# A change to a kernel

A Trainium2 kernel in raw Bass. Each change is traced through the code before it is run; then its result is given, and at the end why.

## The inputs

From the reference program:

~~~python
kernel_name = 'mk_adj_resnorm_d4_adj_r2_ae16e1'
~~~

The reference program's inputs, by name, type and shape:

~~~text
x: float32 [16, 512, 128]
adj: float32 [512, 512]
L0_gnn_alpha_train: float32 [512]
L0_gnn_w: float32 [128, 128]
L0_gnn_d: float32 [128]
L0_gnn_fc_in_w: float32 [128, 128]
L0_gnn_fc_in_b: float32 [128]
L1_gnn_W1: float32 [256, 128]
L1_gnn_b1: float32 [256]
L1_gnn_g1: float32 [256]
L1_gnn_be1: float32 [256]
L1_gnn_W2: float32 [128, 256]
L1_gnn_b2: float32 [128]
L1_gnn_g2: float32 [128]
L1_gnn_be2: float32 [128]
L2_gnn_W: float32 [128, 384]
L3_gnn_W: float32 [128, 128]
L3_gnn_a: float32 [256, 1]
~~~

## The kernel

This version passes the check below. Parts that the changes do not touch are left out, as marked.

~~~python
from contextlib import ExitStack
from math import factorial
import concourse.bass as bass
from concourse import mybir
F32 = mybir.dt.float32
F32R = mybir.dt.float32r
BF16 = mybir.dt.bfloat16
ALU = mybir.AluOpType
ACT = mybir.ActivationFunctionType
AX = mybir.AxisListType
P = 128
B, N, D = 16, 512, 128
# ... lines 13 to 21 left out
def after(b, per, k=None):
    return (b + CREDIT) * per + (per if k is None else k)
def hold(eng, gate):
    eng.sem_inc(gate, 1)
# ... lines 26 to 33 left out
def setup_constants(nc, ctx, m, ins, bank):
    def sb(name, shape, dt=F32):
        return ctx.enter_context(nc.sbuf_tensor(name, shape, dt))
    m.X = sb("X", [P, B, NT, D])
# ... lines 38 to 44 left out
def pairs(eng, steps, depth, step):
# ... lines 46 to 50 left out
    with eng.Fori(lead // 2, steps // 2) as r:
# ... lines 52 to 55 left out
def tile_of(X, b, t):
    return X[:, bass.ds(b, 1), t].rearrange("p a d -> p (a d)")
def batch_of(X, b):
    return X[:, bass.ds(b, 1)].rearrange("p a t d -> p (a t) d")
def batch_flat(X, b):
    return X[:, bass.ds(b, 1)].rearrange("p a t d -> p (a t d)")
class Norm:
    def __init__(self, nc, ctx, m, name):
# ... lines 64 to 70 left out
        self.s_stats, self.s_aggr, self.s_eps, self.s_rstd, self.s_x = (
            ctx.enter_context(nc.semaphore(f"{name}_{x}")) for x in ("stats", "aggr", "eps", "rstd", "x"))
# ... lines 73 to 75 left out
    def credit_apply(self, eng, per=1):
        eng.sem_inc(self.s_x, 4 * CREDIT * per)
# ... lines 78 to 115 left out
    def apply(self, eng, i, parity, r, out):
        eng.wait_ge(self.s_rstd, i + 1)
        hold(eng, self.gate)
        for k in range(4):
            eng.tensor_scalar(out(k), r[:, k], self.aggr[parity][:, k, 0:1], self.rstd[parity][:, k:k + 1],
                              ALU.subtract, ALU.mult).then_inc(self.s_x, 1)
def layer0(nc, m, ins, bank, L1):
    GB = 2
    groups = B // GB
    with ExitStack() as own:
# ... lines 126 to 223 left out
        def order(text):
            items = []
            for word in text.split():
                what, k = (word[:2], int(word[2:])) if word[0] in "#" else (word, sum(w == word for w, _ in items))
                items.append((what, k))
            return items
# ... lines 230 to 247 left out
        def order_of(s, engine):
            if not isinstance(s, int):
                return ORDER
            return {0: FIRST[engine], 1: SECOND[engine], groups: LAST[engine], groups + 1: LATE[engine]}.get(s, ORDER)
# ... lines 252 to 262 left out
        def _(sp):
# ... lines 264 to 267 left out
            for b in range(0, B, 4):
                sp.dma_start(m.X[:, b:b + 4].rearrange("p b t d -> p (b t) d"),
                             ins["x"][b:b + 4].rearrange("b (t p) d -> p (b t) d", p=P)).then_inc(x_in, 16)
            sp.wait_ge(x_in, 16 * (B // 4))
            with sp.Fori(1, groups) as g:
                for bb in range(GB):
# ... lines 274 to 278 left out
                    sp.dma_start(Xf[bb][:], batch_of(m.X, b)).then_inc(x_st[bb], 16)
            sp.wait_ge(g_ps, after(B - 1, NT))
            sp.dma_start(L1.w1[:], ins["L1_gnn_W1"].rearrange("(c p) d -> p c d", p=P)).then_inc(la_w_in, 16)
            sp.dma_start(flat(L1.w2[:]), ins["L1_gnn_W2"]).then_inc(la_w_in, 16)
            with nc.allow_non_contiguous_dma(reason="a few hundred words once"):
                for k, n in enumerate(("b1", "g1", "be1")):
# ... lines 285 to 298 left out
        def _(act):
# ... lines 300 to 325 left out
            def step(s, par, alive, nth):
                for what, k in order_of(s, "ACT"):
# ... lines 328 to 352 left out
                    elif what == "#B":
# ... lines 354 to 356 left out
                    elif what == "#Q":
                        for n, (dst, (_, src)) in enumerate(zip((Pf[:, 0:4], Pf[:, 4:8], Pf[:, 8:9]), Q_BANKS)):
                            act.wait_ge(t_Q, n + 1)
                            act.activation(flat(dst), src, ACT.Copy, scale=40320.0).then_inc(c_Q, 1)
                    elif what == "#C":
                        for n, (dst, (_, src)) in enumerate(zip((cB[:, 0:4], cB[:, 4:8], cB[:, 8:9]), C_BANKS)):
# ... lines 363 to 377 left out
                    elif what == "#x":
                        act.wait_ge(g_ps, after(B - 1, NT))
                        act.copy(flat(Xa[k][0][:]), batch_flat(m.X, k)).then_inc(la_x_hi, 1)
# ... lines 381 to 390 left out
            def aggregate_step(s, par, alive, nth):
                if alive[0] and not (isinstance(s, int) and s < 2):
# ... lines 393 to 395 left out
                    act.copy(flat(Xa[par][0][:]), batch_flat(m.X, s)).then_inc(la_x_hi, 1)
# ... lines 397 to 409 left out
            pairs(act, B, 3, aggregate_step)
        @block.gpsimd
        def _(pool):
# ... lines 413 to 434 left out
            def step(s, par, alive, nth):
                if isinstance(s, int) and s == 0:
# ... lines 437 to 445 left out
                if isinstance(s, int) and s == groups:
# ... lines 447 to 456 left out
        def _(dve):
# ... lines 458 to 494 left out
            def batch_low(b, par):
                dve.wait_ge(la_x_hi, after(b, 1))
                dve.tensor_tensor(flat(Xa[par][1][:]), batch_flat(m.X, b), flat(Xa[par][0][:].bitcast(F32)),
# ... lines 498 to 502 left out
            def step(s, par, alive, nth):
                for what, k in order_of(s, "DVE"):
# ... lines 505 to 534 left out
                    elif what in "nN":
                        u = "nN".index(what)
# ... lines 537 to 540 left out
                    elif what in "aA":
                        u = "aA".index(what)
                        b = s - STAGE[what]
                        norm.apply(dve, (b + CREDIT) * 2 + u, u, four(u),
                                   lambda n: tile_of(m.X, b * GB + n % GB, 2 * u + n // GB))
# ... lines 546 to 551 left out
                    elif what == "#R":
# ... lines 553 to 650 left out
            def aggregate_step(s, par, alive, nth):
                early = isinstance(s, int) and s < 3
# ... lines 653 to 662 left out
            pairs(dve, B, 5, aggregate_step)
        @block.tensor
        def _(pe):
# ... lines 666 to 688 left out
            def step(s, par, alive, nth):
                for what, k in order_of(s, "PE"):
                    if what in STAGE and not alive[STAGE[what]]:
                        continue
                    if what == "y":
# ... lines 694 to 700 left out
                        else:
                            pe.wait_ge(x_lo, after(b, 1))
                            if i == 2 and isinstance(s, int) and s == 0:
# ... lines 704 to 706 left out
                            for q in range(NT):
                                if k == 1 and isinstance(s, int) and s == 0:
# ... lines 709 to 712 left out
                    elif what == "g":
# ... lines 714 to 717 left out
                        if k == 0 and isinstance(s, int) and s == 0:
# ... lines 719 to 724 left out
                    elif what == "p":
                        t = k % NT
                        if k == 0 and isinstance(s, int) and s == 1:
# ... lines 728 to 734 left out
                    elif what == "#R" and k == 1:
                        pe.wait_ge(c_wT, 2)
                        pe.matmul(bank[7][:, 0:D], wTs[:], wT[:], start=True, stop=True).then_inc(t_R, 1)
                    elif what == "#R":
# ... lines 739 to 770 left out
                    elif what == "#w":
                        pe.wait_ge(la_w_in, 2 * 16)
                        pe.wait_ge(g_sb, after(B - 1, NT))
# ... lines 774 to 782 left out
            def aggregate_step(s, par, alive, nth):
                if alive[1]:
                    b = s - 1
                    if isinstance(s, int) and s == 1:
# ... lines 787 to 793 left out
                if alive[2]:
                    b = s - 2
                    if isinstance(s, int) and s == 2:
# ... lines 797 to 803 left out
            pairs(pe, B, 4, aggregate_step)
# ... lines 805 to 810 left out
class Layer1:
    def __init__(self, nc, m):
        self.first = nc.sbuf_base
        self.at = nc.sbuf_base
        def at(name, shape, dt=F32):
# ... lines 816 to 818 left out
            t = nc.alloc_sbuf_tensor_at(name, shape, dt, offset=self.at)
            self.at += -(-words * (2 if dt == BF16 else 4) // 32) * 32
            return t
        self.Hb = at("Hb", [P, CH, B, N])
        self.W2T = at("W2T", [P, CH, P])
        self.par1 = at("par1", [P, 3, CH])
        self.par2 = at("par2", [P, 3, 1])
        self.st1 = at("st1", [P, CH, B, 6])
        self.st2 = at("st2", [P, 1, B, 6])
        self.aff1 = at("aff1", [P, 2, CH])
        self.kept = self.at
        self.Xr = [[at(f"Xa{k}{h}", [P, NT, D], F32R) for h in range(2)] for k in range(2)]
        self.agT = [[at(f"agT{k}{h}", [P, N], F32R) for h in range(2)] for k in range(2)]
        self.W1T = [at(f"W1T{h}", [P, CH, P], F32R) for h in range(2)]
        self.w1 = at("w1", [P, CH, D])
        self.w2 = at("w2", [P, CH, P])
        self.wf = at("wf", [P, CH, P])
        self.at = 170304
        m.Wr = [at(f"Wr{h}", [P, 2 * D], F32R) for h in range(2)]
        m.O = at("O", [P, B, N])
        m.qk_st = at("qk_st", [P, 2, H, N], F32R)
        self.at = 221952
        m.W2 = at("W", [P, 3 * D])
        m.mask_q = at("mask_q", [P, NT, N], BF16)
        m.ones_hd = at("ones_hd", [P, HD])
        m.aff2 = at("aff2", [P, 2, 1])
# ... lines 845 to 850 left out
def batch_norm_affine(nc, m, name, st, par, aff, channels):
    with ExitStack() as own:
# ... lines 853 to 860 left out
        def _(dve):
# ... lines 862 to 870 left out
        def _(pool):
# ... lines 872 to 875 left out
def layer1_second(nc, m, bank, W2T, par2, Hb, aff1, O, st2):
    with ExitStack() as own:
# ... lines 878 to 882 left out
        def _(act):
# ... lines 884 to 889 left out
            pairs(act, B, 1, step)
        @block.vector
        def _(dve):
            dve.sem_inc(o_sb, CREDIT)
            def step(s, par, alive, nth):
                if alive[0]:
                    dve.wait_ge(o_ps, after(s, 1))
                    dve.tensor_scalar(O[:, bass.ds(s, 1)].rearrange("p a n -> p (a n)"), bank[par][:],
                                      par2[:, 0, 0:1], None, ALU.add).then_inc(o_sb, 1)
                if alive[1]:
                    b = s - 1
                    dve.wait_ge(o_sb, after(b, 1))
                    dve.bn_stats(st2[:, 0, bass.ds(b, 1)].rearrange("p a n -> p (a n)"),
                                 O[:, bass.ds(b, 1)].rearrange("p a n -> p (a n)")).then_inc(o_st, 1)
            pairs(dve, B, 2, step)
        @block.tensor
        def _(pe):
            pe.sem_inc(o_ps, CREDIT)
            def step(s, par, alive, nth):
                pe.wait_ge(o_sb, after(s - 2, 1))
                for c in range(CH):
                    pe.wait_ge(relu, after(s, CH, c + 1))
                    last = pe.matmul(bank[par][:], W2T[:, c], hf[par][:, c], start=(c == 0), stop=(c == CH - 1))
                last.then_inc(o_ps, 1)
            pairs(pe, B, 1, step)
def staged(text):
    return [(word.split(":")[0], int(word.split(":")[1])) for word in text.split()]
def layer2(nc, m, ins, bank, wide):
    SCALE = float(HD) ** -0.5
    TILES = H * NT
    EXPS = H * 2
    with ExitStack() as own:
        def sb(name, shape, dt=F32):
            return own.enter_context(nc.sbuf_tensor(name, shape, dt))
        def sem(name):
            return own.enter_context(nc.semaphore(name))
        W, Wr, ones, qk_st, mask_q = m.W2, m.Wr, m.ones_hd, m.qk_st, m.mask_q
        Xf = [sb(f"Xb{k}", [P, NT, D]) for k in range(2)]
        xT = [sb(f"xT{k}", [P, N]) for k in range(2)]
        xTr = [sb(f"xT_{h}", [P, N], F32R) for h in ("hi", "lo")]
        qkT = [sb(f"qkT{k}", [P, 4, N], F32R) for k in range(2)]
        Q_LO, Q_HI, K_HI, K_LO = range(4)
        q_st, k_st = qk_st[:, 0], qk_st[:, 1]
        v = [sb(f"v{k}", [P, NT, D]) for k in range(2)]
        junk = [sb(f"junk{k}", [P, N], BF16) for k in range(2)]
        mx = [sb(f"mx{k}", [P, TILES]) for k in range(2)]
        neg_row = [sb(f"neg_row{k}", [2 * NT, P], F32R) for k in range(2)]
        late = [sb(f"prob{h}", [P, NT, N]) for h in (2, 3)]
        prob = [[nc.alloc_sbuf_tensor_at(f"prob0{h}", [P, NT, N], F32, offset=m.ah_at + h * NT * N * 4)
                 for h in range(2)] + late,
                [sb(f"prob1{h}", [P, NT, N]) for h in range(2)] + late]
        half_sum = [sb(f"half_sum{h}", [P, 2, N]) for h in range(H)]
        oT = sb("oT", [P, N])
        denT = sb("denT", [P, N])
        rec = sb("rec", [P, NT, H, 1])
        r = sb("rb", [P, NT, D])
        on = sb("on", [P, N])
        norm1 = Norm(nc, own, m, "n1")
        norm = Norm(nc, own, m, "n2")
        bn = sem("bn_applied"); b_ps = sem("bn_turned"); res1 = sem("residual1")
        x_f = sem("x_in_place")
        x_ps = sem("x_turned"); x_hi = sem("xT_high"); x_c = sem("xT_out"); x_lo = sem("xT_low")
        q_ps = sem("q_in_psum"); q_hi = sem("q_high"); q_lo = sem("q_low")
        k_ps = sem("k_in_psum"); k_hi = sem("k_high"); k_lo = sem("k_low")
        v_ps = sem("v_in_psum"); v_c = sem("v_out")
        stacked = [sem(f"stacked{h}") for h in range(H)]
        s_ps = sem("scores"); s_mx = sem("row_max")
        n_ps = [sem(f"max_turned{p}") for p in range(2)]
        n_row = [sem(f"neg_row_out{p}") for p in range(2)]
        row_in = [sem(f"row_in{h}") for h in range(H)]
        t_ps = sem("scores_t"); t_exp = sem("exp_done"); h_sum = sem("half_sums")
        dn = sem("denominators"); av = sem("values")
        o_c = sem("outT_out"); d_c = sem("denominatorT_out")
        o_ps = sem("out_turned"); d_ps = sem("denominator_turned")
        rcp = sem("reciprocal"); o_n = sem("out_divided"); o_r = sem("residual")
        gate = sem("gate")
        STACKED = 3 * 16
        block = own.enter_context(nc.Block())
        PE_ORDER = staged("t0:3 s0:2 m:3 D0:4 D1:4 V0:4 V1:4 s1:2 t1:3 s2:2 V2:4 V3:4 s3:2 x:1 t2:3 s4:2 n:2 d:4 o:4 "
                          "s5:2 T:0 q:1 t3:3 s6:2 k:1 v:2 s7:2")
        ACT_ORDER = staged("kh:2 E0:3 mr:3 N:0 E1:3 Y:1 e:4 E2:3 E3:3 y:5 f:4 xh:1 xc:1 nr:2 E4:3 E5:3 qh:1 E6:3 E7:3 vc:2")
# ... lines 971 to 976 stand in the diff
            return {"x": (x_c, after(b, 1)), "q": (q_lo, after(b, 1)), "k": (k_lo, after(b, 1)),
# ... lines 978 to 987 stand in the diff
        @block.sync
        def _(sp):
            for h in range(H):
                sp.sem_inc(row_in[h], CREDIT * 16)
                sp.sem_inc(stacked[h], CREDIT * STACKED)
            def transfer(name, b, bp, s, alive):
                h = int(name[2])
                sp.wait_ge(t_ps, after(b - 1, H, h + 1))
                hold(sp, gate)
                if name[0] == "d":
                    sp.wait_ge(n_row[h // 2], after(b, 1))
                    hold(sp, gate)
                    sp.dma_start(q_st[3 * HD:3 * HD + 1, h].bitcast(F32).rearrange("a (t p) -> a t p", p=P),
                                 neg_row[h // 2][h % 2 * NT:h % 2 * NT + NT].bitcast(F32)).then_inc(row_in[h], 16)
                else:
                    sp.wait_ge(q_lo, after(b, 1))
                    hold(sp, gate)
                    sp.wait_ge(k_lo, after(b, 1))
                    hold(sp, gate)
                    for g, (q, k) in enumerate(((Q_HI, K_HI), (Q_HI, K_LO), (Q_LO, K_HI))):
                        sp.dma_start(qk_st[g * HD:(g + 1) * HD, :, h].bitcast(F32),
                                     qkT[bp][h * HD:(h + 1) * HD, q:k + 1:k - q].bitcast(F32)).then_inc(stacked[h], 16)
            run(sp, SP_ORDER, transfer)
        @block.gpsimd
        def _(pool):
            for s in (x_f, x_lo, o_r):
                pool.sem_inc(s, CREDIT)
            pool.sem_inc(h_sum, CREDIT * H)
            for n in (norm1, norm):
                n.credit_pool(pool)
            def work(name, b, bp, s, alive):
                if name == "g1":
                    norm1.root_and_shift(pool, b + CREDIT, bp)
                elif name == "g2":
                    norm.root_and_shift(pool, b + CREDIT, bp)
                elif name == "X":
                    pool.wait_ge(norm1.s_x, after(b, 4))
                    hold(pool, gate)
                    pool.tensor_copy(batch_flat(m.X, b), flat(Xf[bp][:])).then_inc(x_f, 1)
                elif name == "xl":
                    pool.wait_ge(x_c, after(b, 1))
                    pool.wait_ge(k_ps, after(b - 1, 1))
                    pool.tensor_tensor(xTr[1][:], xT[bp][:], xTr[0][:].bitcast(F32), ALU.subtract).then_inc(x_lo, 1)
                elif name[0] == "S":
                    h = int(name[1])
                    pool.wait_ge(t_exp, after(b, EXPS, 2 * h + 2))
                    pool.wait_ge(dn, after(b - 1, 2))
                    pool.tensor_tensor(flat(half_sum[h][:]), flat(prob[bp][h][:, 0:2]), flat(prob[bp][h][:, 2:4]),
                                       ALU.add).then_inc(h_sum, 1)
                elif name == "r":
                    pool.wait_ge(o_n, after(b, 1))
# ... lines 1039 to 1045 stand in the diff
                act.sem_inc(s, CREDIT)
            act.sem_inc(t_exp, CREDIT * EXPS)
            for n in (norm1, norm):
                n.credit_apply(act)
            def projections_free(b):
                for h in range(H):
                    act.wait_ge(stacked[h], after(b - 2, STACKED))
                act.wait_ge(s_ps, after(b - 2, TILES))
            def work(name, b, bp, s, alive):
                if name == "N":
                    act.wait_ge(b_ps, after(b - 1, 1))
                    hold(act, gate)
                    act.activation(on[:], m.O[:, bass.ds(b, 1)].rearrange("p a n -> p (a n)"), ACT.Identity,
                                   scale=m.aff2[:, 0, 0:1], bias=m.aff2[:, 1, 0:1]).then_inc(bn, 1)
                elif name == "Y":
                    norm1.apply_act(act, b + CREDIT, bp, Xf[bp], lambda k: Xf[bp][:, k])
                elif name == "y":
                    norm.apply_act(act, b + CREDIT, bp, r, lambda k: tile_of(m.X, b, k))
                elif name == "xh":
                    act.wait_ge(x_ps, after(b, 1))
                    act.wait_ge(k_ps, after(b - 1, 1))
                    act.copy(xTr[0][:], ring["x"][:]).then_inc(x_hi, 1)
                elif name == "xc":
                    act.wait_ge(x_ps, after(b, 1))
                    act.wait_ge(v_ps, after(b - 2, 1))
                    act.copy(xT[bp][:], ring["x"][:]).then_inc(x_c, 1)
                elif name == "qh":
                    projections_free(b)
                    act.wait_ge(q_ps, after(b, 1))
                    act.copy(qkT[bp][:, Q_HI], ring["q"][:]).then_inc(q_hi, 1)
                elif name == "kh":
                    projections_free(b)
                    act.wait_ge(k_ps, after(b, 1))
                    act.copy(qkT[bp][:, K_HI], ring["k"][:]).then_inc(k_hi, 1)
                elif name == "vc":
                    act.wait_ge(v_ps, after(b, 1))
                    act.wait_ge(av, after(b - 2, NT))
                    act.copy(flat(v[bp][:]), ring["v"][:]).then_inc(v_c, 1)
                elif name[0] == "E":
                    k = int(name[1])
                    h, half = divmod(k, 2)
                    act.wait_ge(t_ps, after(b, H, h + 1))
                    if k == 0:
                        act.wait_ge(av, after(b - 2, NT))
                        act.wait_ge(h_sum, after(b - 2, H))
                    if k == 4:
                        act.wait_ge(av, after(b - 1, NT))
                        act.wait_ge(h_sum, after(b - 1, H))
                    act.activation(flat(prob[bp][h][:, 2 * half:2 * half + 2]), wide[half][:], ACT.Exp,
                                   scale=SCALE).then_inc(t_exp, 1)
                elif name in ("nr", "mr"):
                    p = "nm".index(name[0])
                    act.wait_ge(n_ps[p], after(b, 1))
                    for h in (2 * p, 2 * p + 1):
                        act.wait_ge(row_in[h], after(b - 1, 16))
                    act.activation(neg_row[p][:], ring[name[0]][0:2 * NT, 0:P], ACT.Copy, scale=-1.0).then_inc(n_row[p], 1)
                elif name == "e":
                    act.wait_ge(dn, after(b, 2))
                    act.wait_ge(d_ps, after(b - 1, 1))
                    act.copy(denT[:], ring["D0"][:]).then_inc(d_c, 1)
                elif name == "f":
                    act.wait_ge(av, after(b, NT))
                    act.wait_ge(o_ps, after(b - 1, 1))
                    act.copy(oT[:], ring["V0"][:]).then_inc(o_c, 1)
            run(act, ACT_ORDER, work)
        @block.vector
        def _(dve):
            for s in (res1, q_lo, k_lo, rcp, o_n):
                dve.sem_inc(s, CREDIT)
            dve.sem_inc(s_mx, CREDIT * TILES)
            norm1.credit_dve(dve)
            norm.credit_dve(dve)
            def work(name, b, bp, s, alive):
                if name == "R":
                    dve.wait_ge(b_ps, after(b, 1))
                    dve.wait_ge(x_ps, after(b - 2, 1))
                    dve.wait_ge(x_f, after(b - 2, 1))
                    hold(dve, gate)
                    dve.tensor_tensor(flat(Xf[bp][:]), ring["T"][:], batch_flat(m.X, b), ALU.add).then_inc(res1, 1)
                elif name == "B":
                    dve.wait_ge(res1, after(b, 1))
                    norm1.statistics(dve, b + CREDIT, bp, Xf[bp])
                    norm1.aggregate(dve, b + CREDIT, bp)
                elif name == "ql":
                    dve.wait_ge(q_hi, after(b, 1))
                    dve.tensor_tensor(qkT[bp][:, Q_LO], ring["q"][:], qkT[bp][:, Q_HI].bitcast(F32),
                                      ALU.subtract).then_inc(q_lo, 1)
                elif name == "kl":
                    dve.wait_ge(k_hi, after(b, 1))
                    dve.tensor_tensor(qkT[bp][:, K_LO], ring["k"][:], qkT[bp][:, K_HI].bitcast(F32),
                                      ALU.subtract).then_inc(k_lo, 1)
                elif name[0] == "u":
                    k = int(name[1])
                    pair, i = divmod(k, NT)
                    for hh in range(2):
                        tile = 2 * k + hh
                        col = (2 * pair + hh) * NT + i
                        dve.wait_ge(s_ps, after(b, TILES, tile + 1))
                        dve.wait_ge(s_mx, after(b, TILES, tile - 1))
                        if tile == 0:
                            dve.wait_ge(n_ps[1], after(b - 2, 1))
                        hold(dve, gate)
                        dve.tensor_tensor_reduce(out=junk[hh][:], in0=bank[4 + hh][:], in1=m.mask_ij[:, i],
                                                 scale=1.0, scalar=3.0 * MASKED, op0=ALU.add, op1=ALU.max,
                                                 accum_out=mx[bp][:, col:col + 1]).then_inc(s_mx, 1)
                elif name == "c1":
                    dve.wait_ge(d_ps, after(b, 1))
                    dve.wait_ge(o_n, after(b - 1, 1))
                    dve.reciprocal(rec[:, :, :, 0],
                                   ring["d"][:].rearrange("p (t h d) -> p t h d", h=H, d=HD)[:, :, :, 0]
                                   ).then_inc(rcp, 1)
                elif name == "c2":
                    dve.wait_ge(o_ps, after(b, 1))
                    dve.wait_ge(rcp, after(b, 1))
                    dve.wait_ge(norm.s_x, after(b - 1, 4))
                    dve.tensor_tensor(r[:].rearrange("p t (h d) -> p t h d", h=H),
                                      ring["o"][:].rearrange("p (t h d) -> p t h d", h=H, d=HD),
                                      rec[:].broadcast_to([P, NT, H, HD]), ALU.mult).then_inc(o_n, 1)
                elif name == "b":
# ... lines 1165 to 1171 stand in the diff
                pe.sem_inc(s, CREDIT)
            pe.sem_inc(s_ps, CREDIT * TILES)
            pe.sem_inc(t_ps, CREDIT * H)
            pe.sem_inc(dn, CREDIT * 2)
# ... lines 1176 to 1184 stand in the diff
            def work(name, b, bp, s, alive):
                out = ring.get(name)
                if out is not None:
                    wait_for_bank(s, alive, name)
                if name == "T":
                    pe.wait_ge(bn, after(b, 1))
                    for t in range(NT):
                        last = pe.transpose(out[:, t * P:t * P + P], on[:, t * P:t * P + P], m.ident[:])
                    last.then_inc(b_ps, 1)
                elif name == "x":
                    pe.wait_ge(norm1.s_x, after(b, 4))
                    for t in range(NT):
                        last = pe.transpose(out[:, t * P:t * P + P], Xf[bp][:, t], m.ident[:])
                    last.then_inc(x_ps, 1)
                elif name == "q":
                    pe.wait_ge(x_lo, after(b, 1))
                    three_pass(pe, out[:], [h[:, 0:D] for h in Wr], [h[:] for h in xTr]).then_inc(q_ps, 1)
                elif name == "k":
                    pe.wait_ge(x_lo, after(b, 1))
                    three_pass(pe, out[:], [h[:, D:2 * D] for h in Wr], [h[:] for h in xTr]).then_inc(k_ps, 1)
                elif name == "v":
                    pe.wait_ge(x_c, after(b, 1))
                    for t in range(NT):
                        last = pe.matmul(out[:, t * P:t * P + P], xT[bp][:, t * P:t * P + P], W[:, 2 * D:],
                                         start=True, stop=True)
                    last.then_inc(v_ps, 1)
                elif name[0] == "s":
                    k = int(name[1])
                    pair, i = divmod(k, NT)
                    if k == 0:
                        pe.wait_ge(q_hi, after(b, 1))
                        pe.wait_ge(k_hi, after(b, 1))
                    pe.wait_ge(s_mx, after(b, TILES, 2 * k))
                    for hh in range(2):
                        c = slice((2 * pair + hh) * HD, (2 * pair + hh + 1) * HD)
                        pe.matmul(bank[4 + hh][:], qkT[bp][c, Q_HI, i * P:i * P + P], qkT[bp][c, K_HI],
                                  start=True, stop=True).then_inc(s_ps, 1)
                elif name in ("n", "m"):
                    p = "nm".index(name)
                    pe.wait_ge(s_mx, after(b, TILES, (p + 1) * TILES // 2))
                    pe.transpose(out[0:2 * NT, 0:P], mx[bp][:, 2 * NT * p:2 * NT * (p + 1)], m.ident[:]).then_inc(n_ps[p], 1)
                elif name[0] == "t":
                    k = int(name[1])
                    pe.wait_ge(row_in[k], after(b, 16))
                    pe.wait_ge(stacked[k], after(b, STACKED))
                    for j in range(NT):
                        if j % 2 == 0:
                            pe.wait_ge(t_exp, after(b, EXPS, 2 * k - 1 + j // 2))
                        pe.matmul(bank[j][:], k_st[:, k, j * P:j * P + P], q_st[:, k], start=True, stop=True)
                    for c in range(4):
                        for j in range(NT):
                            q = slice(32 * j, 32 * j + 32)
                            last = pe.matmul(bank[j][32 * c:32 * c + 32, :], m.identb[q, q], mask_q[q, c],
                                             start=False, stop=True, skip_group_check=True)
                    last.then_inc(t_ps, 1)
                elif name[0] == "D":
                    k = int(name[1])
                    if k == 0:
                        pe.wait_ge(h_sum, after(b, H))
                    for h in range(H):
                        last = pe.matmul(ring["D0"][h * HD:(h + 1) * HD, :], ones[:], half_sum[h][:, k],
                                         start=(k == 0), stop=(k == 1), skip_group_check=True)
                    last.then_inc(dn, 1)
                elif name[0] == "V":
                    k = int(name[1])
                    if k == 0:
                        pe.wait_ge(v_c, after(b, 1))
                        pe.wait_ge(t_exp, after(b, EXPS))
                    for h in range(H):
                        c = slice(h * HD, (h + 1) * HD)
                        last = pe.matmul(ring["V0"][c, :], v[bp][:, k, c], prob[bp][h][:, k],
                                         start=(k == 0), stop=(k == NT - 1), skip_group_check=True)
                    last.then_inc(av, 1)
                elif name == "o":
                    pe.wait_ge(o_c, after(b, 1))
                    for t in range(NT):
                        last = pe.transpose(out[:, t * P:t * P + P], oT[:, t * P:t * P + P], m.ident[:])
                    last.then_inc(o_ps, 1)
                elif name == "d":
                    pe.wait_ge(d_c, after(b, 1))
# ... lines 1265 to 1271 stand in the diff
        def sb(name, shape, dt=F32):
            return own.enter_context(nc.sbuf_tensor(name, shape, dt))
        def sem(name):
            return own.enter_context(nc.semaphore(name))
        WX = sb("WX", [P, D + 2])
        a_sb = sb("a_sb", [P, 2])
        WT = sb("WT", [P, D])
        ones = sb("ones3", [P, P])
        onesb = sb("onesb", [P, P], BF16)
        wB = [sb(f"wB{k}", [P, P]) for k in range(2)]
        Xf = [sb(f"Xc{k}", [P, NT, D]) for k in range(2)]
        xT = [sb(f"xTc{k}", [P, N]) for k in range(2)]
        Wh = [sb(f"Wh{k}", [P, NT, D + 2]) for k in range(2)]
        s12 = [sb(f"s12{k}", [P, NT, 2]) for k in range(2)]
        s2s = [sb(f"s2s{k}", [P, 2, NT]) for k in range(2)]
        junk = [sb(f"junk3{k}", [P, N], BF16) for k in range(2)]
        mx = [sb(f"mx3{k}", [P, NT]) for k in range(2)]
        em = [sb(f"em{k}", [P, 3, NT]) for k in range(2)]
        dg = [sb(f"dg{k}", [P, NT, P], BF16) for k in range(2)]
        rl = [sb(f"rl{k}", [P, NT, N]) for k in range(2)]
        pr = [sb(f"pr{k}", [P, NT, N]) for k in range(2)]
        rec = [sb(f"rec3{k}", [P, NT]) for k in range(2)]
        r = [sb(f"rc{k}", [P, NT, D]) for k in range(2)]
        norm = Norm(nc, own, m, "n3")
        w_in = sem("w_in"); const = sem("const"); wt_ps = sem("WT_in_psum"); wt_c = sem("WT_out")
        wa_ps = sem("Wa_in_psum"); wa_c = sem("Wa_out"); wb_c = sem("Wa_spread")
        x_f = sem("x_copied")
        x_ps = sem("x_turned"); x_c = sem("xT_out")
        wh_ps = sem("Wh_in_psum"); s_c = sem("s_out"); wh_c = sem("Wh_out")
        ss = sem("s2_scaled")
        s2_ps = sem("s2_rows"); s1_ps = sem("s1_rows")
        s_mx = sem("row_max")
        e_m = sem("max_terms")
        d_g = sem("diagonals")
        relu = sem("relu")
        r_ps = sem("mask_and_rows"); e_s = sem("e_summed")
        ex = sem("exp_done"); av = sem("values")
        rcp = sem("reciprocal")
        res = sem("residual")
        stored = [sem(f"stored{k}") for k in range(2)]
        gate = sem("gate")
        half = [bank[3], bank[0]]
        out_bank = [bank[6], bank[7]]
        block = own.enter_context(nc.Block())
        STAGE = dict(x=0, w=0, j=0, i=0, m=0, c=0, g=0, l=0, e=1, E=1, a=2, d=2, r=2, b=2, B=2)
        ORDER = []
        for what in "a a x a a d r r d r r e e w w e e j i E E b m B m m l m c l c l l g c".split():
            ORDER.append((what, sum(w == what for w, _ in ORDER)))
        @block.sync
        def _(sp):
            sp.dma_start(WX[:, 0:D], ins["L3_gnn_W"]).then_inc(w_in, 16)
            with nc.allow_non_contiguous_dma(reason="256 words once"):
                sp.dma_start(a_sb[:], ins["L3_gnn_a"].rearrange("(k p) a -> p (k a)", p=P)).then_inc(w_in, 16)
            sp.wait_ge(w_in, 32)
            for k in range(2):
                sp.sem_inc(stored[k], 16)
            def step(s, par, alive, nth):
                if alive[0]:
                    sp.wait_ge(norm.s_x, after(s, 4))
                    hold(sp, gate)
                    sp.dma_start(out[bass.ds(s, 1)].rearrange("a (t p) d -> p (a t) d", p=P),
                                 r[par][:]).then_inc(stored[par], 16)
            pairs(sp, B, 1, step)
            for k in range(2):
                sp.wait_ge(stored[k], 16 + 16 * (B // 2))
        @block.gpsimd
        def _(pool):
            pool.sem_inc(x_f, CREDIT)
            norm.credit_pool(pool)
            norm.credit_apply(pool)
            for n, ap in enumerate((ones[:], onesb[:], Wh[0][:, :, D:D + 1], Wh[1][:, :, D:D + 1])):
                pool.wait_ge(const, n)
                pool.memset(ap, 1.0).then_inc(const, 1)
            pool.wait_ge(const, 4)
            def step(s, par, alive, nth):
                if alive[0]:
                    pool.wait_ge(x_ps, after(s - 2, 1))
                    if alive[3]:
                        pool.wait_ge(norm.s_x, after(s - 4, 4))
                    pool.tensor_copy(flat(Xf[par][:]), batch_flat(m.X, s)).then_inc(x_f, 1)
                if alive[3]:
                    b = s - 3
                    pool.wait_ge(x_f, after(s if alive[0] else B - 1, 1))
                    norm.root(pool, b + CREDIT, 1 - par)
                    norm.apply(pool, b + CREDIT, 1 - par, r[1 - par], lambda k: r[1 - par][:, k])
            pairs(pool, B, 4, step)
        @block.scalar
        def _(act):
# ... lines 1360 to 1395 left out
            pairs(act, B, 3, step)
        @block.vector
        def _(dve):
# ... lines 1399 to 1414 left out
            def step(s, par, alive, nth):
                for what, k in ORDER:
# ... lines 1417 to 1463 left out
                    elif what == "r":
# ... lines 1465 to 1468 left out
                        dve.scalar_tensor_tensor(out=r[par][:, k], in0=out_bank[h][:, t * (D + 2):t * (D + 2) + D],
                                                 scalar=rec[par][:, k:k + 1], in1=tile_of(m.X, b, k),
# ... lines 1471 to 1474 left out
                    elif what == "B":
                        norm.aggregate(dve, b + CREDIT, par)
            pairs(dve, B, 3, step)
        @block.tensor
        def _(pe):
# ... lines 1480 to 1529 left out
            pairs(pe, B, 3, step)
# ... lines 1531 to 1546 left out
def kernel(**inputs):
# ... lines 1548 to 1556 left out
    out = nc.dram_tensor("out_0_dram", (B, N, D), F32, kind="ExternalOutput").ap()
# ... lines 1558 to 1560 left out
~~~

## The check

Each version is built for the chip and then run in the instruction-level simulator with its race detector on. The run must end, and the outputs must be finite and agree with the reference within bounds. A version can fail by a data race, a semaphore race, a deadlock, NaN or inf, wrong values, a read of memory that it has not written, or a refusal by the build. The simulator fills memory that was never written with NaN and refuses most reads of bytes that still belong to an earlier tile.

## Change 1, to the kernel above

~~~diff
--- before.py
+++ after.py
@@ -971,6 +971,9 @@
         DVE_ORDER = staged("u5:2 R:0 ql:1 u6:2 u7:2 kl:1 B:0 u0:1 b:4 u1:1 u2:1 u3:1 u4:1 c1:3 c2:3")
         POOL_ORDER = staged("xl:1 r:4 S2:3 X:1 S3:3 g1:0 g2:4 S0:2 S1:2")
         SP_ORDER = staged("st3:1 dn1:0 st0:0 dn0:0 st1:0 dn3:0 dn2:0 st2:0")
+        PE_SECOND = staged("T:0 x:1 q:1 k:1")
+        DVE_SECOND = staged("R:0 B:0 ql:1 kl:1 u0:1 u1:1 u2:1 u3:1 u4:1")
+        POOL_SECOND = staged("g1:0 xl:1 X:1")
         RING = [(name, back) for name, back in PE_ORDER if name in ("T", "x", "q", "k", "v", "n", "m", "D0", "V0", "d", "o")]
         ring = {name: bank[6 + n % 2] for n, (name, _) in enumerate(RING)}
         def released(name, b):
@@ -978,10 +981,10 @@
                     "v": (v_c, after(b, 1)), "n": (n_row[0], after(b, 1)), "m": (n_row[1], after(b, 1)),
                     "D0": (d_c, after(b, 1)), "V0": (o_c, after(b, 1)), "d": (rcp, after(b, 1)),
                     "o": (o_n, after(b, 1)), "T": (res1, after(b, 1))}[name]
-        def run(eng, items, act_on):
+        def run(eng, items, act_on, opening={}):
             depth = 1 + max(back for _, back in items)
             def step(s, par, alive, nth):
-                for name, back in items:
+                for name, back in opening.get(s, items) if isinstance(s, int) else items:
                     if alive[back]:
                         act_on(name, s - back, (par + back) % 2, s, alive)
             pairs(eng, B, depth, step)
@@ -1039,7 +1042,7 @@
                     pool.wait_ge(x_f, after(b, 1))
                     hold(pool, gate)
                     pool.tensor_tensor(flat(r[:]), flat(r[:]), batch_flat(m.X, b), ALU.add).then_inc(o_r, 1)
-            run(pool, POOL_ORDER, work)
+            run(pool, POOL_ORDER, work, opening={1: POOL_SECOND})
         @block.scalar
         def _(act):
             for s in (bn, x_hi, x_c, q_hi, k_hi, v_c, n_row[0], n_row[1], o_c, d_c):
@@ -1165,7 +1168,7 @@
                     dve.wait_ge(o_r, after(b, 1))
                     norm.statistics(dve, b + CREDIT, bp, r)
                     norm.aggregate(dve, b + CREDIT, bp)
-            run(dve, DVE_ORDER, work)
+            run(dve, DVE_ORDER, work, opening={1: DVE_SECOND})
         @block.tensor
         def _(pe):
             for s in (b_ps, x_ps, q_ps, k_ps, v_ps, n_ps[0], n_ps[1], o_ps, d_ps):
@@ -1176,9 +1179,11 @@
             pe.sem_inc(av, CREDIT * NT)
             def wait_for_bank(s, alive, item):
                 was = [True] * len(alive) if not isinstance(s, int) else [0 <= s - 1 - k < B for k in range(len(alive))]
-                turns = [(s - 1, was, i) for i in RING] + [(s, alive, i) for i in RING]
-                at = [name for name, _ in RING].index(item)
-                for then, live, (name, back) in turns[at + len(RING) - 1::-1]:
+                now = [i for i in PE_SECOND if i in RING] if isinstance(s, int) and s == 1 else RING
+                then_ = [i for i in PE_SECOND if i in RING] if isinstance(s, int) and s == 2 else RING
+                turns = [(s - 1, was, i) for i in then_] + [(s, alive, i) for i in now]
+                at = [name for name, _ in now].index(item)
+                for then, live, (name, back) in turns[at + len(then_) - 1::-1]:
                     if live[back] and ring[name] is ring[item]:
                         pe.wait_ge(*released(name, then - back))
                         return
@@ -1265,7 +1270,7 @@
                     for t in range(NT):
                         last = pe.transpose(out[:, t * P:t * P + P], denT[:, t * P:t * P + P], m.ident[:])
                     last.then_inc(d_ps, 1)
-            run(pe, PE_ORDER, work)
+            run(pe, PE_ORDER, work, opening={1: PE_SECOND})
 def layer3(nc, m, ins, bank, out):
     SLOPE = 0.2
     with ExitStack() as own:
~~~

### Trace

1. The diff, hunk by hunk.
 - Hunk 1 adds the lists `PE_SECOND`, `DVE_SECOND` and `POOL_SECOND`, before `RING` and `ring` are formed from `PE_ORDER`.
 - Hunk 2 gives `run` an `opening` map, consulted only for an integer `s`.
 - Hunks 3, 4 and 6 pass the list for step 1 to Pool, DVE and PE.
 - Hunk 5 makes `wait_for_bank` build `turns` from `PE_SECOND` when `s` is 1 (`now`) or 2 (`then_`). It touches banks 6 and 7.
 - No buffer, semaphore or operand is added.

2. Does any list lose or add an item? In step 1 only backs 0 and 1 are alive.
 - PE_ORDER filtered gives x:1, T:0, q:1, k:1. `PE_SECOND` is T, x, q, k: the same four, with T moved ahead of x.
 - DVE_ORDER filtered gives R:0, ql:1, kl:1, B:0, u0 to u4. `DVE_SECOND` holds the same nine, with B moved ahead of ql.
 - POOL_ORDER filtered gives xl:1, X:1, g1:0. `POOL_SECOND` holds the same three, with g1 first.
 - The backs agree too, so every semaphore gets the same number of increments in the same batch order.

3. Is step 1 an integer step, and step 2 as well? The lines of `pairs` that set `lead` are left out. The PE depth is 1 + 4 = 5, DVE and Pool also 5, and a pipeline with back 4 needs its first four steps outside the loop. The aggregate code tests `isinstance(s, int) and s == 2` at depth 4, which agrees. For a loop value of `s`, both `now` and `then_` are `RING`, which gives the old expression exactly. The loop `for name, back in opening.get(s, items) if isinstance(s, int) else items` parses as one conditional iterable.

4. Banks. RING in order is m, D0, V0, x, n, d, o, T, q, k, v. Even places take bank 6, odd places bank 7. So x, T and k are in bank 7; q, n and v are in bank 6. `ring` is still built from the whole order, so ACT and DVE read the same banks as PE writes.

5. PE step 1, with `then_` = RING (11 entries) and `now` = [T, x, q, k].
 - T(1): `at` = 0, scan from index 10 down. v, k and q have `was` false; T at index 7 has `was[0]` true and bank 7. The wait is `res1` for batch 0, so R(0) has read the bank.
 - x(0): `at` = 1, scan from index 11, which is T at step 1 in bank 7. The wait is `res1` for batch 1, so R(1) has read T(1)'s output before x(0) overwrites it.
 - q(0): `at` = 2, scan from 12: x and T are bank 7, and no bank 6 item was alive at step 0. No wait, and no earlier batch in this block has bank 6 content.
 - k(0): `at` = 3, scan from 13: q is bank 6, x is bank 7. The wait is `x_c` for batch 0. ACT issues xh then xc, and the Trainium skill's PSUM page calls the ScalarE queue strict FIFO. Beyond that, k(0) waits `x_lo`, and the xl that raises it reads xTr[0], xh's output. Is that read of xTr[0] ordered after xh by a wait? xl waits `x_c`, which follows xh on that same strict FIFO, and neither wait was changed. R(1)'s read of T is covered by x(0)'s earlier wait.

6. PE step 2, with `then_` = [T, x, q, k] at indices 0 to 3 and `now` from index 4.
 - x(1): `at` = 3, scan from 3 + 4 - 1 = 6: V0, D0 and m are not alive; index 3 is k, live, bank 7. The wait is `k_lo` for batch 2 - 1 - 1 = 0. This is the right last user.
 - n(0): `at` = 4, scan from 7: x is bank 7, m and V0 are dead, k is bank 7, q is bank 6. The wait is `q_lo` for batch 0.
 - T(2): o and d are dead, n is bank 6, x(1) is bank 7. The wait is `x_c` for batch 1.
 - q(1): finds n(0), waits `n_row[0]` for batch 0. k(1): finds T(2), waits `res1` for batch 2. v(0): finds q(1), waits `q_lo` for batch 1.
 - At step 3 both lists are RING, and step 2 did run RING, so the scan is true to what was issued.

7. Can T(1) ahead of x(0) close a cycle? T(1) waits `bn` for batch 1. ACT step 1 runs N(1), Y(0), xh(0), xc(0), qh(0). N(1) waits `b_ps` for batch 0, raised by T(0) in PE step 0. Then R(1) waits `b_ps` for batch 1, raised by T(1), plus `x_ps` and `x_f` for batch -1, met by credit. x(0) then waits `norm1.s_x` for batch 0, raised by Y(0), which needs g1(0) from Pool step 0. Nothing in the chain N(1), T(1), R(1) needs x(0). No cycle here.

8. Can B(1) ahead of ql(0), and g1(1) ahead of xl(0), close one? B(1) waits `res1` for batch 1 from R(1), just ahead of it on DVE. g1(1) needs B(1). xl(0) needs `x_c` for batch 0 and comes after g1(1), so q(0) and k(0) now stand behind B(1). B(1) reaches back only to T(1) and N(1), both ahead of q(0) on their engines. The bodies of `statistics`, `aggregate` and `root_and_shift` are left out. A reuse wait in them on batch 0 or -1 would be met by g1(0) or Y(0), and Y(0) needs neither xl(0) nor ql(0).

9. Where do kl(0) and u0(0) to u4(0) in DVE step 1 get their inputs? `k_hi` for batch 0 comes from kh:2, the first item of ACT step 2, which needs `k_ps` for batch 0. ACT step 1 ends with qh(0), needing only `q_ps` and credits. u4(0) needs s4(0), which is behind x(1) on PE. x(1) needs `k_lo`(0), from kl(0) ahead of u0, and Y(1), which needs g1(1). g1(1) is first in Pool step 1 and B(1) is ahead of ql(0). Y(1) on ACT stands behind kh(0) and N(2), and N(2) needs `b_ps` for batch 1, done in PE step 1. The chain is open.

10. Data under the moves. N(1) overwrites `on` after `b_ps` of batch 0, and T(1) reads it after `bn`; N(2) waits `b_ps` for batch 1. B(1) reads Xf[1], while x(0), xl(0) and X(0) use Xf[0], xT[0] and m.X batch 0. ql(0) and kl(0) write qkT[0]. R(2) reuses Xf[0] only after `x_ps` and `x_f` of batch 0. DVE B directly after R carries `dve.wait_ge(res1, after(b, 1))`, so the same-engine read after write is guarded by a semaphore, as the VectorE page of the Trainium skill requires. Pool's g1(1) and xl(0) share no printed buffer.

11. Weighing. The riskiest new access is x(0) writing bank 7 right after T(1), and it is closed by the `res1` wait for batch 1 that the rebuilt `turns` yields. The riskiest ordering, xl(0) behind g1(1), closes because B(1) depends on nothing after it. What remains open is only the unprinted Norm bodies and `pairs`. The forecast is that the version passes.

Verdict before the run: it passes the check (chance of passing: 90 in 100).

### Result

The version passed the check. It also gave the right result on a Trainium2 chip.

## Why change 1 passed

A near version deadlocked:

~~~text
DeadlockException: Deadlock detected!
simulate(): machine quiescent with 16 timeline(s) still parked — deadlock:
  Core 0: PE waits for PL, PL waits for DVE, DVE waits for PE.
  The program has branches, so an instruction said to be still to come may never run.
  Core 0: PE is stuck at I-6058 (Matmult, kernel.py:29): xT_low (Sem138) is 3 and must be >= 4. PL I-4140 (TensorTensor, kernel.py:1034) would add 1, but comes 7 instructions after I-4130, where PL is stuck; 4 more instructions would add to it.
[cut]
~~~

From that version to this one:

~~~diff
--- before.py
+++ after.py
@@ -974,5 +974,4 @@
         PE_SECOND = staged("T:0 x:1 q:1 k:1")
         DVE_SECOND = staged("R:0 B:0 ql:1 kl:1 u0:1 u1:1 u2:1 u3:1 u4:1")
-        DVE_THIRD = staged("u5:2 R:0 u6:2 u7:2 B:0 ql:1 kl:1 u0:1 u1:1 u2:1 u3:1 u4:1")
         POOL_SECOND = staged("g1:0 xl:1 X:1")
         RING = [(name, back) for name, back in PE_ORDER if name in ("T", "x", "q", "k", "v", "n", "m", "D0", "V0", "d", "o")]
@@ -1044,5 +1043,5 @@
                     hold(pool, gate)
                     pool.tensor_tensor(flat(r[:]), flat(r[:]), batch_flat(m.X, b), ALU.add).then_inc(o_r, 1)
-            run(pool, POOL_ORDER, work, opening={1: POOL_SECOND, 2: POOL_SECOND})
+            run(pool, POOL_ORDER, work, opening={1: POOL_SECOND})
         @block.scalar
         def _(act):
@@ -1170,5 +1169,5 @@
                     norm.statistics(dve, b + CREDIT, bp, r)
                     norm.aggregate(dve, b + CREDIT, bp)
-            run(dve, DVE_ORDER, work, opening={1: DVE_SECOND, 2: DVE_THIRD})
+            run(dve, DVE_ORDER, work, opening={1: DVE_SECOND})
         @block.tensor
         def _(pe):
~~~

The most fragile place is Pool step 1, where g1(1) now stands before xl(0). q(0) waits for `x_lo`, so it now also waits for B(1). `DVE_SECOND` puts only `R:0` before `B:0`, and R(1) needs T(1), which `PE_SECOND` issues first. B(1) therefore needs nothing behind q(0), and the chain ends.

The near version also gave Pool that order at step 2. There g1(2) precedes xl(1), while `DVE_THIRD` places `u6:2 u7:2` before `B:0`. u6(0) needs s6(0), which PE issues after q(1), and q(1) waits for xl(1). The message fits: `xT_low` is 3 and must be 4, the missing `TensorTensor` is Pool's, and Pool is stuck 7 instructions before it, likely in g1(2). PE, Pool and DVE form the ring.

Here step 2 falls back to `POOL_ORDER`, with `xl:1` ahead of `g1:0`, so xl(1) does not wait for B(2). Going by the code, `DVE_ORDER` with Pool's early g1 would also close the ring, since B:0 follows ql, u6 and u7; not run. The near version also dropped S0(0) and S1(0), alive at step 2; this version keeps them.

The rule comes from the code and the message: each engine takes its items in list order.

The trace in hindsight. The forecast was right. Step 8 decided it: B(1) reaches back only to T(1) and N(1), both ahead of q(0). Steps 7 and 9 closed the neighbouring chains. Recomputed against the code, the filtered lists, the bank parities and all scans of `turns` for steps 1 and 2 hold. Steps 3 and 8 rested on the left-out lines of `pairs` and `Norm`; the pass settles that neither causes a deadlock here. Step 5's xh-to-xc order rests on the strict FIFO statement, which speaks of the queue; xl's wait on `x_c` is unchanged, and neither run tests that order separately.

To carry over. When an item is moved ahead of another on one engine for a chosen pipeline step, list what its producer engine must issue before the awaited item in that same step, and check that none of it depends on the item pushed back. Check also that the special list keeps every item alive at that step.
